# A change to a kernel

A Trainium2 kernel in raw Bass. Each change is traced through the code before it is run; then its result is given, and at the end why.

## The inputs

From the reference program:

~~~python
kernel_name = 'mk_metaformer_d1_conv_nchw256_r4_a75307'
~~~

The reference program's inputs, by name, type and shape:

~~~text
x: float32 [32, 64, 56, 56]
L0_conv_weight: float32 [64, 64, 3, 3]
L0_conv_gamma: float32 [64]
L0_conv_beta: float32 [64]
L0_ffn_Wr: float32 [64, 8]
L0_ffn_br: float32 [8]
L0_ffn_W1: float32 [8, 64, 64]
L0_ffn_b1: float32 [8, 64]
L0_ffn_g1: float32 [8, 64]
L0_ffn_be1: float32 [8, 64]
L0_ffn_m1: float32 [8, 64]
L0_ffn_v1: float32 [8, 64]
L0_ffn_W2: float32 [8, 64, 64]
L0_ffn_b2: float32 [8, 64]
L0_ffn_g2: float32 [8, 64]
L0_ffn_be2: float32 [8, 64]
L0_ffn_m2: float32 [8, 64]
L0_ffn_v2: float32 [8, 64]
L0_ffn_Wo: float32 [8, 64, 64]
L0_ffn_bo: float32 [8, 64]
~~~

## The kernel

This version passes the check below. Parts that the changes do not touch are left out, as marked.

~~~python
from contextlib import ExitStack
import concourse.bass as bass
from concourse import mybir
F32 = mybir.dt.float32
F32R = mybir.dt.float32r
F16 = mybir.dt.float16
BF16 = mybir.dt.bfloat16
I32 = mybir.dt.int32
ALU = mybir.AluOpType
ACT = mybir.ActivationFunctionType
AX = mybir.AxisListType
P = 128
B, C, H, W = 32, 64, 56, 56
E = 8
PAIRS = E // 2
RP = H // 2
SLOTS = RP + 1
TAPS = 9
GA = 4
KG = RP // GA
XRING = 4
G = 4
BG = B // G
NG = BG * W
UNITS = G * PAIRS
LN_EPS, BN1_EPS, BNF_EPS = 1e-5, 1e-5, 1e-3
SHIFT = 0.125
EXP_MASK = 0x7F800000
SQRT2 = 2.0 ** 0.5
class Schedule:
    def __init__(self, t, split, low_by_vector, centre, var, inv, spread, norm, feat, stack, logits, exp, gate, wb, const):
        self.t, self.split, self.low_by_vector, self.centre = t, split, low_by_vector, centre
        self.var, self.inv, self.spread, self.norm, self.feat = var, inv, spread, norm, feat
        self.stack, self.logits, self.exp, self.gate, self.wb, self.const = stack, logits, exp, gate, wb, const
def slot_group(i):
    return (0 if i == 0 else KG * i + 1), KG * (i + 1) + 1
def metaformer_kernel(nc, x, cw, gamma, beta, Wr, br, W1, b1, g1, be1, m1, v1, W2, b2, g2, be2, m2, v2, Wo, bo, out):
    with ExitStack() as ctx:
        def sb(name, shape, dt, to=ctx):
            return to.enter_context(nc.sbuf_tensor(name, shape, dt))
        def sem(name):
            return ctx.enter_context(nc.semaphore(name))
        XIN_OVER = -(-B // SLOTS)
        y = sb("y", [P, RP, B, W], F16)
        ident = sb("ident", [P, P], F32)
        ones64 = sb("ones64", [P, P], F32)
        centre = sb("centre", [P, P], F32R)
        var_ones = sb("var_ones", [P, 32], F32)
        spread = sb("spread", [P, P], F32R)
        halves = sb("halves", [P, P], F32)
        convw = sb("convw", [P, 3, 2, P], BF16)
# ... lines 52 to 62 left out
        SCALE, OFFSET, SW = bn[:, 0:1], bn[:, 1:2], bn[:, 2:3]
# ... lines 64 to 91 left out
        xc = sb("xc", [P, G, NG], F32)
# ... lines 93 to 97 left out
        feat = sb("feat", [P, W], F32)
        stack = sb("stack", [P, 2, G, NG], F32R)
        gate = sb("gate", [W, 2, E], F32)
# ... lines 101 to 104 left out
        wb = sb("wb", [P, 2, PAIRS, 2, W], F32)
        gconst = sb("gconst", [P, 2, W], F32)
        ps = ctx.enter_context(nc.psum_tensor("ps", [P, 8, 512], F32))
        misc = ps[:, 7]
# ... lines 109 to 128 left out
        s_bn = sem("s_bn")
        x_loaded = sem("x_loaded")
        t_done = sem("t_done")
        clip_done = sem("clip_done")
        x1_done = sem("x1_done")
        ph_done = sem("ph_done")
        pl_done = [sem(f"pl_done{g}") for g in range(G)]
        centre_done = sem("centre_done")
        xc_done = sem("xc_done")
        var_done = sem("var_done")
        root_steps = sem("root_steps")
        root_done = sem("root_done")
        rs_done = sem("rs_done")
        d_rs = sem("d_rs")
        rb_full = sem("rb_full")
        rb_done = sem("rb_done")
        u_done = sem("u_done")
        shi_done = sem("shi_done")
        slo_done = sem("slo_done")
        feat_done = sem("feat_done")
        logits_done = sem("logits_done")
        gate_sub = sem("gate_sub")
        gate_exp = sem("gate_exp")
        gate_done = sem("gate_done")
        wb_full = sem("wb_full")
        wb_done = sem("wb_done")
        g_full = sem("g_full")
        g_done = sem("g_done")
        x1g_done = sem("x1g_done")
        d_feat = sem("d_feat")
        d_gate = sem("d_gate")
        z1_full = [sem(f"z1_full{i}") for i in range(2)]
# ... lines 161 to 168 left out
        stored = [[sem(f"stored{i}_{g}") for g in range(G)] for i in range(2)]
        RING2, RINGA, RINGS = 2, GA, 2 * GA
        x_pairs = x.rearrange("b c (k two) w -> b c k two w", two=2)
        N_CW, N_W2, N_FFN = 4, 4, 21
        FOLD_VAR = 4
        FOLD_TMP = 23
        FOLD_ALL = 36
        FOLD_DVE = 7
        DVE_SPREAD = 12
        HALVES = 2 * UNITS
        STEADY = Schedule(
            t=(1, 3, 7, 9),
            split=(3, 5, 9, 11),
            low_by_vector=(),
            centre=(5, 7, 11, 13),
            var=15,
            inv=17,
            spread=(20, 21, 22, 23),
            norm=(21, 21, 23, 23),
            feat=(23, 23, 25, 25),
            stack=(25, 29, 35, 39),
            logits=27, exp=28, gate=29, wb=31, const=33)
        AHEAD = Schedule(t=(0, 0, 0, 0), split=(1, 2, 3, 4), low_by_vector=(0, 1, 2, 3), centre=(2, 3, 4, 5), var=6, inv=7,
                         spread=(8, 9, 10, 11), norm=(8, 9, 10, 11), feat=(9, 10, 11, 12), stack=(12, 15, 35, 39),
                         logits=13, exp=13, gate=14, wb=15, const=33)
        LAST_AHEAD = 15
        AT_CONST = (2, 3, 8, 9)
        def groups_at(when, h):
            return [g for g in range(G) if when[g] == h]
        def x1_low(ops, eng, q, s, g):
            eng.wait_ge(ph_done, G * q + g + 1)
            ops.tensor_tensor(pl[:, g % 2, :], o[:, s, BG * g:BG * g + BG, :].rearrange("p b w -> p (b w)"),
                              ph[:, g % 2, :].bitcast(F32), ALU.subtract).then_inc(pl_done[g], 1)
        def body_of_chunks(eng, chunk):
            chunk(0, 0, 0, True, False)
            with eng.Fori(0, RP // 2 - 1) as j:
                chunk(2 * j + 1, 1, j, False, False)
                chunk(2 * j + 2, 0, j + 1, False, False)
            chunk(RP - 1, 1, RP // 2 - 1, False, True)
        def prep_half(prep, k, s, j, last, half):
            if not last:
                prep(STEADY, k + 1, 1 - s, j + s, half)
            prep(STEADY, k, s, j, half + HALVES)
        def body_of_images(eng, image, between=lambda: None):
            with eng.Fori(0, B // XRING - 1) as r:
                for i in range(XRING):
                    image(XRING * r + i, i, r, 0)
            between()
            for i in range(XRING):
                image(B - XRING + i, i, B // XRING - 1, XRING - 1 - i)
        with nc.Block() as block:
            @block.sync
            def _(sp):
                for s in stored[0] + stored[1]:
                    sp.sem_inc(s, 16)
                for h in range(2):
                    sp.dma_start(cwt[64 * h:64 * h + 64], cw).then_inc(s_cw, 16)
                    sp.dma_start(gb[64 * h:64 * h + 64, 0:1], gamma.rearrange("(c o) -> c o", o=1)).then_inc(s_cw, 16)
                def load_image(b, slot):
                    xb = x_pairs[b] if isinstance(b, int) else x_pairs[bass.ds(b, 1)].rearrange("o c k t w -> (o c) k t w")
                    sp.dma_start(xa[0:64, slot, 1:SLOTS, :], xb[:, :, 1, :]).then_inc(s_xa[slot], 16)
                    sp.dma_start(xa[64:128, slot, 0:RP, :], xb[:, :, 0, :]).then_inc(s_xa[slot], 16)
                sp.wait_ge(s_zero, 1)
                for b in range(XRING):
                    load_image(b, b)
                with sp.Fori(0, B // XRING - 1) as r:
                    for i in range(XRING):
                        sp.wait_ge(a_split, XRING * r + i + 1)
                        load_image(XRING * r + XRING + i, i)
                def load_chunk(q):
                    xq = x[:, :, bass.ds(2 * q, 2), :] if not isinstance(q, int) else x[:, :, 2 * q:2 * q + 2, :]
                    for h in range(2):
                        sp.dma_start(xin[64 * h:64 * h + 64], xq[:, :, h, :].rearrange("b c w -> c b w")).then_inc(x_loaded, 16)
                sp.wait_ge(a_split, B - XRING + XIN_OVER)
                load_chunk(0)
                sp.wait_ge(x1_done, G + RING2)
                load_chunk(1)
                def store(k, s, g):
                    images = slice(BG * g, BG * g + BG)
                    oq = out[images, :, bass.ds(2 * k, 2), :] if not isinstance(k, int) else out[images, :, 2 * k:2 * k + 2, :]
                    sp.wait_ge(out_done, G * k + g + 2)
                    for h in range(2):
                        sp.dma_start(oq[:, :, h, :].rearrange("b c w -> c b w"),
                                     o[64 * h:64 * h + 64, s, images]).then_inc(stored[s][g], 16)
                def chunk(k, s, loads):
                    store(k, s, 0)
                    if loads:
                        sp.wait_ge(x1_done, G * k + 2 * G + RING2)
                        load_chunk(k + 2)
                    for g in range(1, G):
                        store(k, s, g)
                with sp.Fori(0, RP // 2 - 1) as j:
                    for s in range(2):
                        chunk(2 * j + s, s, True)
                chunk(RP - 2, 0, False)
                chunk(RP - 1, 1, False)
                for s in stored[0] + stored[1]:
                    sp.wait_ge(s, 32 * (RP // 2) + 16)
            @block.gpsimd
            def _(pool):
                for s, n in ((x1_done, RING2), (u_done, G)):
                    pool.sem_inc(s, n)
                nc.gpsimd.memset(ident[:], 0.0).then_inc(s_const, 1)
                nc.gpsimd.memset(halves[:], 0.0).then_inc(s_const, 1)
                nc.gpsimd.memset(ones64[:], 0.0)
                nc.gpsimd.memset(var_ones[:], 0.0)
                nc.gpsimd.memset(tmp[:, 0:P], 0.0).then_inc(s_const, 1)
                pool.wait_ge(s_const, 3)
                nc.gpsimd.affine_select(out=ident[:], in_=ident[:], compare_op=ALU.not_equal, fill=1.0, base=0,
                                        pattern=[[-1, P]], channel_multiplier=1).then_inc(s_const, 1)
                for n, base in enumerate((0, C, -C)):
                    pool.wait_ge(s_const, 4 + n)
                    nc.gpsimd.affine_select(out=halves[:], in_=halves[:], compare_op=ALU.not_equal, fill=0.5, base=base,
                                            pattern=[[-1, P]], channel_multiplier=1).then_inc(s_const, 1)
                for h in range(2):
                    pool.wait_ge(s_const, 7 + h)
                    nc.gpsimd.memset(ones64[64 * h:64 * h + 64, 64 * h:64 * h + 64], 1.0 / C).then_inc(s_const, 1)
                for h in range(2):
                    pool.wait_ge(s_const, 9 + h)
                    nc.gpsimd.memset(var_ones[64 * h:64 * h + 64, h:h + 1], 1.0 / C).then_inc(s_const, 1)
                for g in range(G):
                    pool.wait_ge(s_const, 11 + g)
                    nc.gpsimd.affine_select(out=tmp[:, 0:P].rearrange("p (h m) -> p h m", h=2), in_=tmp[:, 0:P].rearrange("p (h m) -> p h m", h=2),
                                            compare_op=ALU.not_equal, fill=-0.5, base=-32 * g,
                                            pattern=[[-1, 2], [0, C]], channel_multiplier=1).then_inc(s_const, 1)
                dma = pool.dma_start
                for i, vec in enumerate((g1, v1, b1, m1, be1, g2, v2)):
                    dma(rows[:, i, :], vec.rearrange("(o e) h -> o (e h)", o=1).broadcast_to([P, E * C])).then_inc(s_ffn, 16)
# ... lines 297 to 303 left out
                for h in range(2):
                    dma(brb[:, h, :], br.rearrange("(o e) -> o e", o=1).broadcast_to([W, E])).then_inc(s_ffn, 16)
                pool.wait_ge(s_zero, 2)
                for h in range(2):
                    dma(wr[64 * h:64 * h + 64, h, :], Wr).then_inc(s_ffn, 16)
# ... lines 309 to 311 left out
                T = nc.gpsimd
                count = [0]
                def step(ins):
                    count[0] += 1
                    ins.then_inc(f_pool, 1)
                    pool.wait_ge(f_pool, count[0])
                def inverse_root(var, first):
                    step(T.tensor_tensor(var, var, first, ALU.mult))
                    step(T.tensor_tensor(var, var, first, ALU.mult))
                    step(T.tensor_scalar(var, var, -0.5, 1.5, ALU.mult, ALU.add))
                    step(T.tensor_tensor(first, first, var, ALU.mult))
                r1 = lambda i: rows[:, i, :]
                c1 = lambda i: cols[:, i, :]
                pool.wait_ge(s_ffn, 16 * N_FFN)
                pool.wait_ge(s_dve, DVE_SPREAD)
                step(T.tensor_scalar(r1(1), r1(1), BNF_EPS, None, ALU.add))
                step(T.tensor_scalar(r1(6), r1(6), BNF_EPS, None, ALU.add))
                step(T.tensor_scalar(c1(1), c1(1), BNF_EPS, None, ALU.add))
                step(T.tensor_tensor(r1(2), r1(2), r1(3), ALU.subtract))
                step(T.tensor_tensor(c1(2), c1(2), c1(3), ALU.subtract))
                step(T.tensor_scalar(wr[:], wr[:], 1.0 / B, None, ALU.mult))
                pool.wait_ge(f_act, 6)
                inverse_root(r1(1), r1(3))
                inverse_root(c1(1), c1(5))
                inverse_root(r1(6), tmp[:])
                step(T.tensor_tensor(r1(6), tmp[:], r1(5), ALU.mult))
                step(T.tensor_tensor(c1(1), c1(5), c1(0), ALU.mult))
                step(T.tensor_tensor(r1(1), r1(3), r1(0), ALU.mult))
                step(T.tensor_tensor(r1(2), r1(2), r1(1), ALU.mult))
                step(T.tensor_tensor(tmp[:], wraw[:].rearrange("p e h -> p (e h)"), r1(1), ALU.mult))
                step(T.tensor_tensor(r1(2), r1(2), r1(4), ALU.add))
                step(T.tensor_tensor(c1(2), c1(2), c1(1), ALU.mult))
                step(T.tensor_tensor(bias2[:], c1(2), c1(4), ALU.add))
                step(T.tensor_scalar(negb2[:], bias2[:], -1.0, None, ALU.mult))
                for q in range(PAIRS):
                    for h in range(2):
                        half = slice(64 * h, 64 * h + 64)
                        step(T.tensor_copy(c2sel[half, q, 2 * q + h:2 * q + h + 1], bias2[half, q:q + 1]))
                w2f = w2raw[:].rearrange("p q m -> p (q m)")
                pool.wait_ge(s_w2, 16 * N_W2)
                step(T.tensor_tensor(w2f, w2f, r1(6), ALU.mult))
                def x1(q, s, j, g):
                    if g == 0:
                        pool.wait_ge(x_loaded, 32 * q + 32)
                    pool.wait_ge(stored[s][g], 32 * j + 16)
                    pool.wait_ge(clip_done, G * q + g + 1)
                    og = o[:, s, BG * g:BG * g + BG, :]
                    nc.gpsimd.tensor_tensor(og, xin[:, BG * g:BG * g + BG, :],
                                            t[:, g].rearrange("p (b w) -> p b w", w=W), ALU.add).then_inc(x1_done, 1)
                def norm(q, g):
                    pool.wait_ge(rb_done, G * q + g + 1)
                    nc.gpsimd.tensor_tensor(xc[:, g], xc[:, g], t[:, g], ALU.mult).then_inc(u_done, 1)
                def add_const(k, s, g):
                    if g == 0:
                        pool.wait_ge(g_done, k + 2)
                    og = o[:, s, BG * g:BG * g + BG, :]
                    nc.gpsimd.tensor_tensor(og, og, gconst[:, s:s + 1, :].broadcast_to([P, BG, W]), ALU.add).then_inc(x1g_done, 1)
                def prep(at, q, s, j, h):
                    for g in groups_at(at.split, h):
                        if g not in at.low_by_vector:
                            x1_low(nc.gpsimd, pool, q, s, g)
                    for g in groups_at(at.t, h):
                        x1(q, s, j, g)
                    for g in groups_at(at.norm, h):
                        norm(q, g)
                def chunk(k, s, j, first, last):
                    for n in range(UNITS):
                        unit = UNITS * k + n
                        prep_half(prep, k, s, j, last, 2 * n)
                        if n == 0:
                            pool.wait_ge(wb_done, k + 1)
                        pool.wait_ge(relu1_done, unit + 2)
                        nc.gpsimd.tensor_tensor(v[:, n % 2, 1].rearrange("p (b w) -> p b w", w=W),
                                                v[:, n % 2, 1].rearrange("p (b w) -> p b w", w=W),
                                                wb[:, s, n % PAIRS, 1:2, :].broadcast_to([P, BG, W]),
                                                ALU.mult).then_inc(v1_done, 1)
                        for g in groups_at(AT_CONST, n):
                            add_const(k, s, g)
                        prep_half(prep, k, s, j, last, 2 * n + 1)
                for h in range(LAST_AHEAD + 1):
                    prep(AHEAD, 0, 0, 0, h)
                body_of_chunks(pool, chunk)
            @block.tensor
            def _(pe):
                for s, n in ((a_conv, RINGS), (centre_done, RING2), (z2_full[0], RING2), (z2_full[1], RING2), (l3_done, RING2)):
                    pe.sem_inc(s, n)
                mm = nc.tensor.matmul
                pe.wait_ge(s_act, 2)
# ... lines 400 to 404 left out
                def centre_image(b, i):
                    pe.wait_ge(a_split, b + 1)
                    for g in range(GA):
                        lo, hi = slot_group(g)
                        pe.wait_ge(a_signed, GA * b + g + 1)
                        at = ps[:, g, 0:(hi - lo) * W]
                        mm(at, centre[:], xhi[:, i % 2, lo:hi, :], start=True, stop=False)
                        mm(at, centre[:], xlo[:, i % 2, lo:hi, :], start=False, stop=True).then_inc(a_centred, 1)
                def conv_image(b, i):
                    for g in range(GA):
                        pe.wait_ge(a_signed, GA * b + g + 1 + RINGA)
                        pe.wait_ge(a_kept, GA * b + g + 1)
                        at = ps[:, GA + g, 0:KG * W]
                        for kx in range(3):
                            for nxt in range(2):
                                last = mm(at, convw[:, kx, nxt, :], sgn[:, i % 2, KG * g + nxt:KG * g + nxt + KG, kx:kx + W],
                                          start=(kx + nxt == 0), stop=(kx + nxt == 3))
                        last.then_inc(a_conv, 1)
                pe.wait_ge(s_act, 3)
                centre_image(0, 0)
                def image(b, i, r, left):
                    if not isinstance(b, int) or left:
                        centre_image(b + 1, i + 1)
                    conv_image(b, i)
# ... lines 429 to 434 left out
                def layer1(k, n):
                    unit, g, q = UNITS * k + n, n // PAIRS, n % PAIRS
                    if q == 0:
                        pe.wait_ge(slo_done, G * k + g + 1 + G)
                    for par in range(2):
                        pe.wait_ge(hlo_done[par], unit + 1)
                        at = ps[:, 2 * (n % 2) + par, 0:NG]
                        mm(at, w1hi[:, P * q:P * q + P], stack[:, par, g, :], start=True, stop=False)
                        mm(at, w1lo[:, P * q:P * q + P], stack[:, par, g, :], start=False, stop=True).then_inc(z1_full[par], 1)
                def layer2(k, n):
                    unit, q = UNITS * k + n, n % PAIRS
                    for par in range(2):
                        pe.wait_ge(hlo_done[par], unit + 1 + RING2)
                        pe.wait_ge((v0_done, relu1_done)[par], unit + 1)
                        at = ps[:, 4 + par, 0:NG]
                        mm(at, w2hi[:, q, :], hhi[:, n % 2, par, :], start=True, stop=False)
                        mm(at, w2lo[:, q, :], hhi[:, n % 2, par, :], start=False, stop=False)
                        mm(at, w2hi[:, q, :], hlo[:, n % 2, par, :], start=False, stop=True).then_inc(z2_full[par], 1)
                def layer3(k, n):
                    unit, g, q = UNITS * k + n, n // PAIRS, n % PAIRS
                    pe.wait_ge(v0_done, unit + 2)
                    pe.wait_ge(v1_done, unit + 1)
                    if q == 0:
                        pe.wait_ge(out_done, G * k + g + 1)
                    for par in range(2):
                        last = mm(ps[64 * par:64 * par + 64, 6, 0:NG], wo[:, q, :], v[:, n % 2, par, :],
                                  start=(q == 0), stop=(q == PAIRS - 1))
                    last.then_inc(l3_done, 1)
                def prep(at, q, s, j, h):
                    for g in groups_at(at.centre, h):
                        pe.wait_ge(pl_done[g], q + 1)
                        pe.wait_ge(xc_done, G * q + g + 1)
                        if g == 0:
                            pe.wait_ge(g_done, q + 1)
                        mm(misc[:, 0:NG], centre[:], ph[:, g % 2, :], start=True, stop=False)
                        mm(misc[:, 0:NG], centre[:], pl[:, g % 2, :], start=False, stop=True).then_inc(centre_done, 1)
                    if h == at.var:
                        pe.wait_ge(xc_done, G * q + G + 1)
                        for g in range(G):
                            last = mm(misc[32 * g:32 * g + 32, 0:NG], var_ones[:], t[:, g, :], start=True, stop=True)
                        last.then_inc(var_done, 1)
                    for g in groups_at(at.spread, h):
                        if g == 0:
                            pe.wait_ge(rs_done, q + 1)
                        else:
                            pe.wait_ge(rb_done, G * q + g)
                        r = slice(32 * g, 32 * g + 32)
                        mm(misc[:, 0:NG], spread[r, :], rhi[r, :], start=True, stop=False)
                        mm(misc[:, 0:NG], spread[r, :], rlo[r, :], start=False, stop=True).then_inc(rb_full, 1)
                    if h == at.logits:
                        pe.wait_ge(feat_done, q + 1)
                        pe.wait_ge(rb_done, G * q + G)
                        mm(misc[0:W, 0:2 * E], feat[:], wr[:].rearrange("p a e -> p (a e)"), start=True, stop=True).then_inc(logits_done, 1)
                    if h == at.wb:
                        pe.wait_ge(gate_done, q + 1)
                        for pair in range(PAIRS):
                            for par in range(2):
                                col = (2 * pair + par) * W
                                for half in range(2):
                                    e = 2 * pair + half
                                    mm(misc[64 * half:64 * half + 64, col:col + W], gate_w[:, par, e:e + 1].broadcast_to([P, C]),
                                       ident[:, 0:W], start=True, stop=True)
                        mm(misc[0:2 * E, NG:NG + W], gate_w[:].rearrange("p a e -> p (a e)"), ident[:, 0:W],
                           start=True, stop=True).then_inc(wb_full, 1)
                    if h == at.const:
                        pe.wait_ge(wb_done, q + 1)
                        mm(misc[:, 0:W], expert_const[:], wT[:], start=True, stop=True).then_inc(g_full, 1)
                def chunk(k, s, j, first, last):
                    for n in range(UNITS):
                        if n + 1 < UNITS:
                            layer1(k, n + 1)
                        elif not last:
                            layer1(k + 1, 0)
                        prep_half(prep, k, s, j, last, 2 * n)
                        layer2(k, n)
                        prep_half(prep, k, s, j, last, 2 * n + 1)
                        if n:
                            layer3(k, n - 1)
                        elif not first:
                            layer3(k - 1, UNITS - 1)
                    if last:
                        layer3(k, UNITS - 1)
                for h in range(AHEAD.logits):
                    prep(AHEAD, 0, 0, 0, h)
                pe.wait_ge(f_pool, FOLD_ALL)
                for q in range(PAIRS):
                    last = mm(ps[0:2 * E, 3, 0:C], c2sel[:, q, :], wo[:, q, :], start=(q == 0), stop=(q == PAIRS - 1))
                last.then_inc(s_pe, 1)
                pe.wait_ge(f_dve, FOLD_DVE)
                for h in range(AHEAD.logits, LAST_AHEAD + 1):
                    if h == AHEAD.wb:
                        layer1(0, 0)
                    prep(AHEAD, 0, 0, 0, h)
                body_of_chunks(pe, chunk)
            @block.scalar
            def _(act):
                for s, n in ((a_signed, RINGA), (a_kept, RINGA), (relu1_done, 1), (xc_done, 1), (g_done, 1)):
                    act.sem_inc(s, n)
                A = nc.scalar.activation
                act.wait_ge(s_dve, 6)
                A(bn[:, 8:9], bn[:, 7:8], ACT.Sqrt, scale=1.0 / (C * TAPS - 1)).then_inc(s_act, 1)
                A(cwsign[:, :, 1:4, :], cwt[0:64].rearrange("p ci ky kx -> p kx ky ci"), ACT.Sign).then_inc(s_act, 1)
                act.preload_act_table_set("natural_log_exp_and_others")
                act.wait_ge(s_pe, 1)
                A(convw[:, 0:2].rearrange("p k a m -> p (k a m)"), ps[:, 0, :], ACT.Copy)
                A(convw[:, 2].rearrange("p a m -> p (a m)"), ps[:, 1, 0:256], ACT.Copy).then_inc(s_act, 1)
                def sign_image(b, i):
                    act.wait_ge(a_conv, GA * b + GA)
                    for g in range(GA):
                        lo, hi = slot_group(g)
                        act.wait_ge(a_centred, GA * b + g + 1)
                        A(sgn[:, i % 2, lo:hi, 1:W + 1], ps[:, g, 0:(hi - lo) * W].rearrange("p (k w) -> p k w", w=W),
                          ACT.Sign).then_inc(a_signed, 1)
                def keep_image(b):
                    for g in range(GA):
                        act.wait_ge(a_conv, GA * b + g + 1 + RINGS)
                        yb = y[:, KG * g:KG * g + KG, b, :] if isinstance(b, int) else \
                            y[:, KG * g:KG * g + KG, bass.ds(b, 1), :].rearrange("p k o w -> p (k o) w")
                        A(yb, ps[:, GA + g, 0:KG * W].rearrange("p (k w) -> p k w", w=W), ACT.Copy).then_inc(a_kept, 1)
                act.wait_ge(s_zero, 2)
                sign_image(0, 0)
                def image(b, i, r, left):
                    if not isinstance(b, int) or left:
                        sign_image(b + 1, i + 1)
                    keep_image(b)
                def fold_roots():
                    act.wait_ge(f_pool, FOLD_VAR)
                    count = 0
                    for var, first in ((rows[:, 1, :], rows[:, 3, :]), (cols[:, 1, :], cols[:, 5, :]), (rows[:, 6, :], tmp[:])):
                        A(first, var, ACT.Ln).then_inc(f_act, 1)
                        act.wait_ge(f_act, count + 1)
                        A(first, first, ACT.Exp, scale=-0.5).then_inc(f_act, 1)
                        count += 2
# ... lines 568 to 572 left out
                def relu_hi(k, n):
                    unit = UNITS * k + n
                    for par in range(2):
                        act.wait_ge(z1_full[par], unit + 1)
                        act.wait_ge(z2_full[par], unit + 1)
                        A(hhi[:, n % 2, par, :], ps[:, 2 * (n % 2) + par, 0:NG], ACT.Relu).then_inc(hhi_done[par], 1)
                def relu1(k, n):
                    unit = UNITS * k + n
                    act.wait_ge(z2_full[1], unit + 1 + RING2)
                    act.wait_ge(l3_done, unit + 1)
                    A(v[:, n % 2, 1, :], ps[:, 5, 0:NG], ACT.Relu, bias=bias2[:, n % PAIRS:n % PAIRS + 1]).then_inc(relu1_done, 1)
                def prep(at, q, s, j, h):
                    for g in groups_at(at.split, h):
                        act.wait_ge(x1_done, G * q + g + 1 + RING2)
                        act.wait_ge(centre_done, G * q + g + 1)
                        A(ph[:, g % 2, :], o[:, s, BG * g:BG * g + BG, :].rearrange("p b w -> p (b w)"), ACT.Copy).then_inc(ph_done, 1)
                    for g in groups_at(at.centre, h):
                        act.wait_ge(centre_done, G * q + g + 1 + RING2)
                        act.wait_ge(slo_done, G * q + g + 1)
                        A(t[:, g], misc[:, 0:NG], ACT.Square)
                        A(xc[:, g, :], misc[:, 0:NG], ACT.Copy).then_inc(xc_done, 1)
                    for g in groups_at(at.t, h):
                        act.wait_ge(u_done, G * q + g + 1)
                        yq = y[:, q, BG * g:BG * g + BG, :] if isinstance(q, int) else \
                            y[:, bass.ds(q, 1), BG * g:BG * g + BG, :].rearrange("p o b w -> p (o b) w")
                        A(t[:, g].rearrange("p (b w) -> p b w", w=W), yq, ACT.Identity, bias=OFFSET, scale=SCALE).then_inc(t_done, 1)
                    if h == at.var:
                        act.wait_ge(var_done, q + 1)
                        A(rs[:], misc[:, 0:NG], ACT.Ln, bias=LN_EPS).then_inc(root_steps, 1)
                        act.wait_ge(root_steps, 2 * q + 1)
                        A(rs[:], rs[:], ACT.Exp, scale=-0.5).then_inc(root_steps, 1)
                        act.wait_ge(root_steps, 2 * q + 2)
                        A(sq[:], rs[:], ACT.Square).then_inc(root_done, 1)
                    for g in groups_at(at.spread, h):
                        act.wait_ge(rb_full, G * q + g + 1)
                        A(t[:, g], misc[:, 0:NG], ACT.Copy).then_inc(rb_done, 1)
                    for g in groups_at(at.stack, h):
                        act.wait_ge(u_done, G * q + g + 1 + G)
                        for par in range(2):
                            half = slice(64 * par, 64 * par + 64)
                            A(stack[half, par, g, :], xc[half, g, :], ACT.Copy, bias=SHIFT).then_inc(shi_done, 1)
                    if h == at.exp:
                        act.wait_ge(gate_sub, q + 1)
                        A(gate_e[:], gate[:], ACT.Exp).then_inc(gate_exp, 1)
                    if h == at.wb:
                        act.wait_ge(wb_full, q + 1)
                        A(wT[:], misc[0:2 * E, NG:NG + W], ACT.Copy)
                        A(wb[:, s].rearrange("p a b w -> p (a b w)"), misc[:, 0:NG], ACT.Copy).then_inc(wb_done, 1)
                    if h == at.const:
                        act.wait_ge(g_full, q + 1)
                        A(gconst[:, s, :], misc[:, 0:W], ACT.Copy).then_inc(g_done, 1)
                def chunk(k, s, j, first, last):
                    for n in range(UNITS):
                        if n + 1 < UNITS:
                            relu_hi(k, n + 1)
                        elif not last:
                            relu_hi(k + 1, 0)
                        prep_half(prep, k, s, j, last, 2 * n)
                        relu1(k, n)
                        prep_half(prep, k, s, j, last, 2 * n + 1)
                act.wait_ge(s_bn, 1)
                for h in range(LAST_AHEAD + 1):
                    prep(AHEAD, 0, 0, 0, h)
                relu_hi(0, 0)
                body_of_chunks(act, chunk)
            @block.vector
            def _(dve):
                V = nc.vector
                for s, n in ((slo_done, G), (hlo_done[0], RING2), (hlo_done[1], RING2), (v0_done, 1), (out_done, 1)):
                    dve.sem_inc(s, n)
                V.memset(xa[:, :, 0:1, :], 0.0)
                V.memset(xa[:, :, RP:SLOTS, :], 0.0).then_inc(s_zero, 1)
# ... lines 645 to 651 left out
                def step(ins):
                    count[0] += 1
                    ins.then_inc(s_dve, 1)
                    dve.wait_ge(s_dve, count[0])
# ... lines 656 to 666 left out
                def fold_parts():
                    def then(ins):
                        folded[0] += 1
                        ins.then_inc(f_dve, 1)
                        dve.wait_ge(f_dve, folded[0])
# ... lines 672 to 681 left out
                    then(V.tensor_tensor(w2l, w2f, w2h.bitcast(F32), ALU.subtract))
                def split(b, i, r):
                    s4 = i % XRING
                    dve.wait_ge(s_xa[s4], 32 * (r + i // XRING) + 32)
                    if not (isinstance(b, int) and b < 2):
                        dve.wait_ge(a_centred, GA * b - GA)
                    V.tensor_copy(xhi[:, i % 2], xa[:, s4]).then_inc(a_hi, 1)
                    dve.wait_ge(a_hi, b + 1)
                    V.tensor_tensor(xlo[:, i % 2], xa[:, s4], xhi[:, i % 2].bitcast(F32), ALU.subtract).then_inc(a_split, 1)
                def image_stats(b):
                    for g in range(GA):
                        dve.wait_ge(a_kept, GA * b + g + 1 + RINGA)
                        k = slice(KG * g, KG * g + KG)
                        if isinstance(b, int):
                            yb, sb_ = y[:, k, b, :], stats[:, b, g, :]
                        else:
                            yb = y[:, k, bass.ds(b, 1), :].rearrange("p k o w -> p (k o) w")
                            sb_ = stats[:, bass.ds(b, 1), g, :].rearrange("p o s -> p (o s)")
                        last = V.bn_stats(sb_, yb)
                    last.then_inc(a_stats, 1)
# ... lines 702 to 711 left out
                def image(b, i, r, left):
                    if not isinstance(b, int) or left >= 2:
                        split(b + 2, i + 2, r)
                    image_stats(b)
# ... lines 716 to 724 left out
                V.scalar_tensor_tensor(out=bn[:, 5:6], in0=bn[:, 14:15], scalar=bn[:, 14:15], in1=bn[:, 5:6],
                                       op0=ALU.mult, op1=ALU.add).then_inc(a_stats, 1)
                dve.wait_ge(s_pe, 3)
                V.tensor_scalar(bn[:, 13:14], ps[:, 0, 1:2], SW, None, ALU.mult).then_inc(d_bn, 1)
                dve.wait_ge(d_bn, 1)
                V.tensor_scalar(bn[:, 10:11], var, SW, BN1_EPS, ALU.mult, ALU.add).then_inc(a_stats, 1)
                dve.wait_ge(s_act, 4)
                V.reciprocal(bn[:, 15:16], bn[:, 11:12]).then_inc(d_bn, 1)
                dve.wait_ge(d_bn, 2)
                V.tensor_scalar(bn[:, 14:15], bn[:, 15:16], SW, None, ALU.mult).then_inc(d_bn, 1)
                dve.wait_ge(d_bn, 3)
                V.tensor_scalar(SCALE, bn[:, 14:15], gb[:, 0:1], None, ALU.mult).then_inc(d_bn, 1)
                dve.wait_ge(d_bn, 4)
                V.tensor_scalar(bn[:, 14:15], mean, SCALE, None, ALU.mult).then_inc(d_bn, 1)
                dve.wait_ge(d_bn, 5)
                V.tensor_tensor(OFFSET, gb[:, 1:2], bn[:, 14:15], ALU.subtract).then_inc(s_bn, 1)
                def relu_lo(k, n, par):
                    dve.wait_ge(hhi_done[par], UNITS * k + n + 1)
                    V.scalar_tensor_tensor(out=hlo[:, n % 2, par, :], in0=ps[:, 2 * (n % 2) + par, 0:NG], scalar=0.0,
                                           in1=hhi[:, n % 2, par, :].bitcast(F32), op0=ALU.max, op1=ALU.subtract).then_inc(hlo_done[par], 1)
                def v0(k, s, n):
                    unit, q = UNITS * k + n, n % PAIRS
                    if n == 0:
                        dve.wait_ge(wb_done, k + 1)
                    dve.wait_ge(z2_full[0], unit + 1 + RING2)
                    dve.wait_ge(l3_done, unit + 1)
                    V.scalar_tensor_tensor(out=v[:, n % 2, 0, :].rearrange("p (b w) -> p b w", w=W),
                                           in0=ps[:, 4, 0:NG].rearrange("p (b w) -> p b w", w=W), scalar=negb2[:, q:q + 1],
                                           in1=wb[:, s, q, 0:1, :].broadcast_to([P, BG, W]),
                                           op0=ALU.max, op1=ALU.mult).then_inc(v0_done, 1)
                def add_out(k, s, g):
                    dve.wait_ge(l3_done, UNITS * k + PAIRS * g + PAIRS + RING2)
                    dve.wait_ge(x1g_done, G * k + g + 1)
                    og = o[:, s, BG * g:BG * g + BG, :].rearrange("p b w -> p (b w)")
                    V.tensor_tensor(og, ps[:, 6, 0:NG], og, ALU.add).then_inc(out_done, 1)
                GATE_STEPS, RS_STEPS = 4, 3
                def prep(at, q, s, j, h):
                    for g in groups_at(at.t, h):
                        dve.wait_ge(t_done, G * q + g + 1)
                        V.tensor_scalar(t[:, g, :], t[:, g, :], 1.0, -1.0, ALU.min, ALU.max).then_inc(clip_done, 1)
                    for g in groups_at(at.split, h):
                        if g in at.low_by_vector:
                            x1_low(V, dve, q, s, g)
                    if h == at.inv:
                        dve.wait_ge(root_done, q + 1)
                        V.scalar_tensor_tensor(out=sq[:], in0=misc[:, 0:NG], scalar=LN_EPS, in1=sq[:],
                                               op0=ALU.add, op1=ALU.mult).then_inc(d_rs, 1)
                        dve.wait_ge(d_rs, RS_STEPS * q + 1)
                        V.scalar_tensor_tensor(out=rs[:], in0=sq[:], scalar=-3.0, in1=rs[:],
                                               op0=ALU.add, op1=ALU.mult).then_inc(d_rs, 1)
                        dve.wait_ge(d_rs, RS_STEPS * q + 2)
                        V.tensor_copy(rhi[:], rs[:]).then_inc(d_rs, 1)
                        dve.wait_ge(d_rs, RS_STEPS * q + 3)
                        V.tensor_tensor(rlo[:], rs[:], rhi[:].bitcast(F32), ALU.subtract).then_inc(rs_done, 1)
                    for g in groups_at(at.feat, h):
                        dve.wait_ge(u_done, G * q + g + 1 + G)
                        V.tensor_reduce(feat4[:, g, :], xc[:, g, :].rearrange("p (b w) -> p w b", w=W), AX.X, ALU.add).then_inc(d_feat, 1)
                        if g == G - 1:
                            dve.wait_ge(d_feat, G * q + G)
                            V.tensor_reduce(feat[:], feat4[:].rearrange("p g w -> p w g"), AX.X, ALU.add).then_inc(feat_done, 1)
                    for g in groups_at(at.stack, h):
                        for par in range(2):
                            half = slice(64 * par, 64 * par + 64)
                            other = slice(64 - 64 * par, 128 - 64 * par)
                            dve.wait_ge(shi_done, 2 * (G * q + g) + par + 1)
                            last = V.scalar_tensor_tensor(out=stack[other, par, g, :], in0=xc[half, g, :], scalar=SHIFT,
                                                          in1=stack[half, par, g, :].bitcast(F32), op0=ALU.add, op1=ALU.subtract)
                        last.then_inc(slo_done, 1)
                    if h == at.logits:
                        dve.wait_ge(logits_done, q + 1)
                        V.tensor_tensor(gate[:].rearrange("p a e -> p (a e)"), misc[0:W, 0:2 * E], brb[:].rearrange("p a e -> p (a e)"), ALU.add).then_inc(d_gate, 1)
                        dve.wait_ge(d_gate, GATE_STEPS * q + 1)
                        V.tensor_reduce(gate_s[:, :, 0:1], gate[:], AX.X, ALU.max).then_inc(d_gate, 1)
                        dve.wait_ge(d_gate, GATE_STEPS * q + 2)
                        V.tensor_tensor(gate[:], gate[:], gate_s[:, :, 0:1].broadcast_to([W, 2, E]), ALU.subtract).then_inc(gate_sub, 1)
                    if h == at.gate:
                        dve.wait_ge(gate_exp, q + 1)
                        V.tensor_reduce(gate_s[:, :, 0:1], gate_e[:], AX.X, ALU.add).then_inc(d_gate, 1)
                        dve.wait_ge(d_gate, GATE_STEPS * q + 3)
                        V.reciprocal(gate_s[:, :, 1:2], gate_s[:, :, 0:1]).then_inc(d_gate, 1)
                        dve.wait_ge(d_gate, GATE_STEPS * q + 4)
                        V.tensor_tensor(gate_w[0:W], gate_e[:], gate_s[:, :, 1:2].broadcast_to([W, 2, E]), ALU.mult).then_inc(gate_done, 1)
                def chunk(k, s, j, first, last):
                    for n in range(UNITS):
                        ahead = (k, n + 1) if n + 1 < UNITS else (k + 1, 0)
                        if not (last and n + 1 == UNITS):
                            relu_lo(*ahead, 0)
                        v0(k, s, n)
                        if not (last and n + 1 == UNITS):
                            relu_lo(*ahead, 1)
                        if n == 0 and not first:
                            add_out(k - 1, 1 - s, G - 1)
                        elif n and n % PAIRS == 0:
                            add_out(k, s, n // PAIRS - 1)
                        prep_half(prep, k, s, j, last, 2 * n)
                        prep_half(prep, k, s, j, last, 2 * n + 1)
                    if last:
                        add_out(k, s, G - 1)
# ... lines 823 to 835 left out
_INS = ["x", "L0_conv_weight", "L0_conv_gamma", "L0_conv_beta", "L0_ffn_Wr", "L0_ffn_br", "L0_ffn_W1", "L0_ffn_b1",
        "L0_ffn_g1", "L0_ffn_be1", "L0_ffn_m1", "L0_ffn_v1", "L0_ffn_W2", "L0_ffn_b2", "L0_ffn_g2", "L0_ffn_be2",
        "L0_ffn_m2", "L0_ffn_v2", "L0_ffn_Wo", "L0_ffn_bo"]
def kernel(**inputs):
# ... lines 840 to 844 left out
    for name in _INS:
        a = _np.ascontiguousarray(inputs[name])
        arrays[f"in_{name}"] = a
        args.append(nc.dram_tensor(f"in_{name}", a.shape, mybir.dt.from_np(a.dtype), kind="ExternalInput").ap())
    args.append(nc.dram_tensor("out", (B, C, H, W), F32, kind="ExternalOutput").ap())
# ... lines 850 to 853 left out
~~~

## The check

Each version is built for the chip and then run in the instruction-level simulator with its race detector on. The run must end, and the outputs must be finite and agree with the reference within bounds. A version can fail by a data race, a semaphore race, a deadlock, NaN or inf, wrong values, a read of memory that it has not written, or a refusal by the build. The simulator fills memory that was never written with NaN and refuses most reads of bytes that still belong to an earlier tile.

## Change 1, to the kernel above

~~~diff
--- before.py
+++ after.py
@@ -28,9 +28,11 @@
 EXP_MASK = 0x7F800000
 SQRT2 = 2.0 ** 0.5
 class Schedule:
-    def __init__(self, t, split, low_by_vector, centre, var, inv, spread, norm, feat, stack, logits, exp, gate, wb, const):
+    def __init__(self, t, split, low_by_vector, centre, var, inv, spread, norm, norm_by_vector, feat, stack,
+                 logits, exp, gate, wb, const):
         self.t, self.split, self.low_by_vector, self.centre = t, split, low_by_vector, centre
-        self.var, self.inv, self.spread, self.norm, self.feat = var, inv, spread, norm, feat
+        self.var, self.inv, self.spread, self.norm = var, inv, spread, norm
+        self.norm_by_vector, self.feat = norm_by_vector, feat
         self.stack, self.logits, self.exp, self.gate, self.wb, self.const = stack, logits, exp, gate, wb, const
 def slot_group(i):
     return (0 if i == 0 else KG * i + 1), KG * (i + 1) + 1
@@ -141,8 +143,8 @@
         rs_done = sem("rs_done")
         d_rs = sem("d_rs")
         rb_full = sem("rb_full")
-        rb_done = sem("rb_done")
-        u_done = sem("u_done")
+        rb_done = [sem(f"rb_done{g}") for g in range(G)]
+        u_done = [sem(f"u_done{g}") for g in range(G)]
         shi_done = sem("shi_done")
         slo_done = sem("slo_done")
         feat_done = sem("feat_done")
@@ -185,11 +187,13 @@
             inv=17,
             spread=(20, 21, 22, 23),
             norm=(21, 21, 23, 23),
+            norm_by_vector=(),
             feat=(23, 23, 25, 25),
             stack=(25, 29, 35, 39),
             logits=27, exp=28, gate=29, wb=31, const=33)
         AHEAD = Schedule(t=(0, 0, 0, 0), split=(1, 2, 3, 4), low_by_vector=(0, 1, 2, 3), centre=(2, 3, 4, 5), var=6, inv=7,
-                         spread=(8, 9, 10, 11), norm=(8, 9, 10, 11), feat=(9, 10, 11, 12), stack=(12, 15, 35, 39),
+                         spread=(8, 9, 10, 11), norm=(8, 9, 10, 11),
+                         norm_by_vector=(0, 1, 2, 3), feat=(9, 10, 11, 12), stack=(12, 15, 35, 39),
                          logits=13, exp=13, gate=14, wb=15, const=33)
         LAST_AHEAD = 15
         AT_CONST = (2, 3, 8, 9)
@@ -266,7 +270,7 @@
                     sp.wait_ge(s, 32 * (RP // 2) + 16)
             @block.gpsimd
             def _(pool):
-                for s, n in ((x1_done, RING2), (u_done, G)):
+                for s, n in ((x1_done, RING2), *((u, 1) for u in u_done)):
                     pool.sem_inc(s, n)
                 nc.gpsimd.memset(ident[:], 0.0).then_inc(s_const, 1)
                 nc.gpsimd.memset(halves[:], 0.0).then_inc(s_const, 1)
@@ -359,8 +363,8 @@
                     nc.gpsimd.tensor_tensor(og, xin[:, BG * g:BG * g + BG, :],
                                             t[:, g].rearrange("p (b w) -> p b w", w=W), ALU.add).then_inc(x1_done, 1)
                 def norm(q, g):
-                    pool.wait_ge(rb_done, G * q + g + 1)
-                    nc.gpsimd.tensor_tensor(xc[:, g], xc[:, g], t[:, g], ALU.mult).then_inc(u_done, 1)
+                    pool.wait_ge(rb_done[g], q + 1)
+                    nc.gpsimd.tensor_tensor(xc[:, g], xc[:, g], t[:, g], ALU.mult).then_inc(u_done[g], 1)
                 def add_const(k, s, g):
                     if g == 0:
                         pool.wait_ge(g_done, k + 2)
@@ -373,7 +377,8 @@
                     for g in groups_at(at.t, h):
                         x1(q, s, j, g)
                     for g in groups_at(at.norm, h):
-                        norm(q, g)
+                        if g not in at.norm_by_vector:
+                            norm(q, g)
                 def chunk(k, s, j, first, last):
                     for n in range(UNITS):
                         unit = UNITS * k + n
@@ -476,14 +481,19 @@
                     for g in groups_at(at.spread, h):
                         if g == 0:
                             pe.wait_ge(rs_done, q + 1)
+                        elif g - 1 in at.norm_by_vector:
+                            pe.wait_ge(u_done[g - 1], q + 2)
                         else:
-                            pe.wait_ge(rb_done, G * q + g)
+                            pe.wait_ge(rb_done[g - 1], q + 1)
                         r = slice(32 * g, 32 * g + 32)
                         mm(misc[:, 0:NG], spread[r, :], rhi[r, :], start=True, stop=False)
                         mm(misc[:, 0:NG], spread[r, :], rlo[r, :], start=False, stop=True).then_inc(rb_full, 1)
                     if h == at.logits:
                         pe.wait_ge(feat_done, q + 1)
-                        pe.wait_ge(rb_done, G * q + G)
+                        if G - 1 in at.norm_by_vector:
+                            pe.wait_ge(u_done[G - 1], q + 2)
+                        else:
+                            pe.wait_ge(rb_done[G - 1], q + 1)
                         mm(misc[0:W, 0:2 * E], feat[:], wr[:].rearrange("p a e -> p (a e)"), start=True, stop=True).then_inc(logits_done, 1)
                     if h == at.wb:
                         pe.wait_ge(gate_done, q + 1)
@@ -592,7 +602,7 @@
                         A(t[:, g], misc[:, 0:NG], ACT.Square)
                         A(xc[:, g, :], misc[:, 0:NG], ACT.Copy).then_inc(xc_done, 1)
                     for g in groups_at(at.t, h):
-                        act.wait_ge(u_done, G * q + g + 1)
+                        act.wait_ge(u_done[g], q + 1)
                         yq = y[:, q, BG * g:BG * g + BG, :] if isinstance(q, int) else \
                             y[:, bass.ds(q, 1), BG * g:BG * g + BG, :].rearrange("p o b w -> p (o b) w")
                         A(t[:, g].rearrange("p (b w) -> p b w", w=W), yq, ACT.Identity, bias=OFFSET, scale=SCALE).then_inc(t_done, 1)
@@ -604,10 +614,11 @@
                         act.wait_ge(root_steps, 2 * q + 2)
                         A(sq[:], rs[:], ACT.Square).then_inc(root_done, 1)
                     for g in groups_at(at.spread, h):
-                        act.wait_ge(rb_full, G * q + g + 1)
-                        A(t[:, g], misc[:, 0:NG], ACT.Copy).then_inc(rb_done, 1)
+                        if g not in at.norm_by_vector:
+                            act.wait_ge(rb_full, G * q + g + 1)
+                            A(t[:, g], misc[:, 0:NG], ACT.Copy).then_inc(rb_done[g], 1)
                     for g in groups_at(at.stack, h):
-                        act.wait_ge(u_done, G * q + g + 1 + G)
+                        act.wait_ge(u_done[g], q + 2)
                         for par in range(2):
                             half = slice(64 * par, 64 * par + 64)
                             A(stack[half, par, g, :], xc[half, g, :], ACT.Copy, bias=SHIFT).then_inc(shi_done, 1)
@@ -776,8 +787,12 @@
                         V.tensor_copy(rhi[:], rs[:]).then_inc(d_rs, 1)
                         dve.wait_ge(d_rs, RS_STEPS * q + 3)
                         V.tensor_tensor(rlo[:], rs[:], rhi[:].bitcast(F32), ALU.subtract).then_inc(rs_done, 1)
+                    for g in groups_at(at.spread, h):
+                        if g in at.norm_by_vector:
+                            dve.wait_ge(rb_full, G * q + g + 1)
+                            V.tensor_tensor(xc[:, g], xc[:, g], misc[:, 0:NG], ALU.mult).then_inc(u_done[g], 1)
                     for g in groups_at(at.feat, h):
-                        dve.wait_ge(u_done, G * q + g + 1 + G)
+                        dve.wait_ge(u_done[g], q + 2)
                         V.tensor_reduce(feat4[:, g, :], xc[:, g, :].rearrange("p (b w) -> p w b", w=W), AX.X, ALU.add).then_inc(d_feat, 1)
                         if g == G - 1:
                             dve.wait_ge(d_feat, G * q + G)
~~~

### Trace

**Step 1. The hunks in order.**
- `Schedule` gains the field `norm_by_vector`.
- `rb_done` and `u_done` each become a list of G = 4 semaphores, one per group.
- `STEADY` gets `norm_by_vector=()`, and `AHEAD` gets `(0, 1, 2, 3)`.
- The gpsimd prime changes from `u_done` += 4 to each `u_done[g]` += 1.
- Pool `norm` waits on `rb_done[g]` at `q + 1` and increments `u_done[g]`. Pool `prep` skips it for groups in `norm_by_vector`.
- Tensor `spread` and `logits` wait on `u_done` at `q + 2` or on `rb_done` at `q + 1`, depending on `norm_by_vector`.
- Scalar `t` waits for `u_done[g]` at `q + 1`, and `stack` waits at `q + 2`. The copy from `misc` (PSUM bank 7) to `t[:, g]` is skipped for groups in `norm_by_vector`.
- Vector gains a product `xc[:, g]` times `misc[:, 0:NG]`, incrementing `u_done[g]`, and `feat` waits for `u_done[g]` at `q + 2`.

**Step 2. Build questions.** Both `Schedule` calls pass keywords and both supply the new field. `*((u, 1) for u in u_done)` unpacks legally inside the tuple. Six more semaphores are added. The printed names come to well under a hundred, and the Trainium skill's overview gives 256 per core, so space is unlikely to bind. No buffer grows. The remaining uses of `rb_done` and `u_done` in the printed code are all indexed. The left-out lines of the engine blocks cannot be checked for further uses.

**Step 3. Is the new Vector operand legal?** `V.tensor_tensor(xc[:, g], xc[:, g], misc[:, 0:NG], ALU.mult)` has one SBUF input and one PSUM input, and writes F32 SBUF. The Trainium skill's PSUM page allows VectorE at most one tensor input from PSUM, and this instruction has exactly one. NG = 8 * 56 = 448, which fits in the 512 floats of bank 7. All operands start at partition 0. The operand is legal.

**Step 4. Priming run by hand for q = 0.** Each `u_done[g]` starts at 1.
- Scalar `t` at h = 0 waits for `u_done[g]` at 1, which the prime meets.
- The spread for g = 0 on tensor waits for `rs_done` at 1 and increments `rb_full` to 1.
- Vector at h = 8 waits for `rb_full` at 1, multiplies, and raises `u_done[0]` to 2.
- Tensor at h = 9, g = 1, waits for `u_done[0]` at `q + 2` = 2, so bank 7 is not rewritten before the Vector read completes.
- The same holds to g = 3, leaving `rb_full` = 4 and every `u_done[g]` = 2. Logits at h = 13 waits for `u_done[3]` at 2, which is reached.

**Step 5. Is `xc` written before Vector multiplies it, and are the in-place results ordered?** Scalar writes `xc` with `.then_inc(xc_done, 1)`. Tensor's variance waits for `xc_done` at `G * q + G + 1` = 5, which is the prime of 1 plus four. `var_done` then leads to scalar's `root_done`, and that to Vector's `inv`, so Vector starts after all four copies. The reader `feat` on the same engine waits for `u_done[g]` at 2, which the product itself raises. Scalar `stack` at h = 12 and 15 waits for the same value. This closes without a race.

**Step 6. Can two increments of `u_done[g]` be confused?** The prime is on gpsimd and the first product's increment is on Vector. Vector's product depends, through `centre_done`, `pl_done` and `ph_done`, on `x1_done` from gpsimd's `x1`, which gpsimd issues after its prime. Also, `t_done` itself needs `u_done[g]` at 1, so the prime has already landed before any product. The value 2 can only mean prime plus product.

**Step 7. `rb_done` after the preamble.** The only printed increment is in scalar `prep`:
`if g not in at.norm_by_vector:` … `.then_inc(rb_done[g], 1)`.
Under `AHEAD` all four groups are in the tuple, so no increment happens for q = 0. The scalar primes are `a_signed`, `a_kept`, `relu1_done`, `xc_done` and `g_done`. The gpsimd, tensor, vector and sync primes do not name `rb_done` either. Hence every `rb_done[g]` is 0 when `body_of_chunks` starts.

Does a later call repeat q = 0 with `STEADY` over the spread halves? `prep_half` calls `prep(STEADY, k, s, j, half + HALVES)` with HALVES = 2 * 16 = 32, so for k = 0 it covers h = 32 to 63. `spread=(20, 21, 22, 23)` is outside that range. No increment for q = 0 comes from there.

**Step 8. The first steady trip, k = 0, preparing q = 1.** `chunk(0, 0, 0, True, False)` calls `prep(STEADY, 1, 1, 0, half)` for halves 0 to 31.
- Halves 1 to 17: scalar `t` waits for `u_done[g]` at 2, which holds from step 4. `split`, `centre`, `var` and `inv` do not use the changed semaphores.
- Half 20: tensor g = 0 waits for `rs_done` at 2 and raises `rb_full` to 5. Scalar waits for `rb_full` at 4 * 1 + 0 + 1 = 5, copies into `t[:, 0]`, and raises `rb_done[0]` from 0 to 1.
- Half 21: tensor g = 1 is not in the empty tuple, so it runs `pe.wait_ge(rb_done[g - 1], q + 1)`, meaning `rb_done[0]` at 2. The value is 1.
- Half 21 on gpsimd: `norm(1, 0)` runs `pool.wait_ge(rb_done[g], q + 1)`, also `rb_done[0]` at 2.

**Step 9. Can anything raise `rb_done[0]` to 2?** The next increment is scalar's copy for q = 2 in chunk k = 1. Before that, scalar at half 21 of k = 0 waits for `rb_full` at 6, and that comes from tensor's g = 1 matmuls, which sit behind the stuck wait. Tensor waits on scalar, scalar waits on tensor, and gpsimd waits on the same count. Vector later stops at half 23 on `u_done[0]` at 3, which only gpsimd's `norm` would supply. Sync stops at a store waiting for `out_done`. The cycle is closed and independent of timing.

**Step 10. Was the old count sound?** Formerly scalar incremented the single `rb_done` four times in the preamble, so for q = 1, g = 0 the wait of `G * q + g + 1` = 5 matched. The new counts `q + 1` assume one increment per chunk including chunk 0, and chunk 0's now goes only to `u_done`. The mismatch is therefore real and permanent: after chunk q, `rb_done[g]` can be at most q.

**Step 11. Remaining places, briefly.** `t[:, g]` keeps the squares through the `AHEAD` spread, and its next writer waits for `u_done[g]` at 2, raised after the `rb_full` that follows the variance matmuls. PE matmuls complete in program order, so that reuse is closed. No data race is met before half 21 of chunk 0.

**Step 12. Weighing.** The preamble should run correctly. In the first chunk, tensor and gpsimd should both block on `rb_done[0]` reaching 2 while it stands at 1. This happens on every schedule, ahead of any stored final result. The forecast is a deadlock.

Verdict before the run: it deadlocks (chance of passing: 2 in 100).

### Result

The version deadlocked.

~~~text
DeadlockException: Deadlock detected!
simulate(): machine quiescent with 20 timeline(s) still parked — deadlock:
  core 0 I-1661: parked on SemWait { wait: SyncWait { sync_type: semaphore, id: 141, ant_name: Some("rb_done0"), wait_mode: sem_ge_imm, wait_value: Some(2), wait_reg: None }, receive_overhead_ns: 29 }
  core 0 I-3607: parked on SemWait { wait: SyncWait { sync_type: semaphore, id: 140, ant_name: Some("rb_full"), wait_mode: sem_ge_imm, wait_value: Some(6), wait_reg: None }, receive_overhead_ns: 8 }
  core 0 I-5064: parked on SemWait { wait: SyncWait { sync_type: semaphore, id: 165, ant_name: Some("hhi_done0"), wait_mode: sem_ge_imm, wait_value: Some(13), wait_reg: None }, receive_overhead_ns: 7 }
  core 0 I-552: parked on SemWait { wait: SyncWait { sync_type: semaphore, id: 141, ant_name: Some("rb_done0"), wait_mode: sem_ge_imm, wait_value: Some(2), wait_reg: None }, receive_overhead_ns: 35 }
[cut]
~~~

## Trying a fix

Steps 7 to 10 found this fault: `rb_done0` is awaited at 2 by I-1661 and I-552 while it holds 1, and I-3607 awaits `rb_full` at 6. A repair can supply each semaphore's missing count; one prime on scalar serves all three `q + 1` waits.

~~~diff
--- before.py
+++ after.py
@@ -539,5 +539,5 @@
             @block.scalar
             def _(act):
-                for s, n in ((a_signed, RINGA), (a_kept, RINGA), (relu1_done, 1), (xc_done, 1), (g_done, 1)):
+                for s, n in ((a_signed, RINGA), (a_kept, RINGA), (relu1_done, 1), (xc_done, 1), (g_done, 1), *((r, 1) for r in rb_done)):
                     act.sem_inc(s, n)
                 A = nc.scalar.activation
~~~

With the prime, the copy for chunk q raises `rb_done[g]` to `q + 1` for every q from 1, so the steady waits match, and no q = 0 code waits on it. Prime and copies share the scalar engine, so none overtakes. The next copy follows, through `u_done` and `rb_full`, the waits on the current one. The risk is a fault in the later chunks that the deadlock hid, but the steady data path is otherwise unchanged. Chance of passing: 93 in 100.

The patched version passed the check.

The run confirms the arithmetic: with the prime every steady wait is met, and no fault behind the deadlock showed in later chunks; the patched version was not run on a chip. It cures the fault, adds no cross-engine order and gives up no part of the change. Lowering the three `rb_done` waits to `q` would also do. The prime covers all groups unconditionally, so it fits only while `AHEAD` lists all four.

## Why change 1 failed

The rule that decides the case, from the code, is that a `wait_ge` threshold must be reachable by the prime plus the increments that do not themselves depend on that wait having passed. The Trainium skill's page on debugging hangs lists unsatisfiable semaphore waits as a cause, so a chip would hang too (not run). The kernel before the change was protected because scalar raised the single `rb_done` four times in the preamble.

The trace in hindsight. Step 8 decided it, on the count established in step 7.

Step 9 is false in "Vector later stops at half 23 on `u_done[0]` at 3". Scalar sticks at half 21, in n = 10, after `relu_hi(k, 11)`, so `hhi_done[0]` is 12. At n = 11 Vector calls `relu_lo(*ahead, 0)` before halves 22 and 23, and that waits for 12 + 1 = 13, as the message prints. It never reaches half 23.

Step 12 is false in "ahead of any stored final result". By the code, Vector runs `add_out(k, s, n // PAIRS - 1)` at n = 4 and n = 8, before the stall at n = 10, so `out_done` reaches 3 and sync's stores of groups 0 and 1 of chunk 0 are issued first.

Step 2 left open whether unseen lines use the two names. The failing run got past the build, which settles that the added semaphores fit, and the patched version passed with those lines as they are.

To carry over. When one counting semaphore is split per group and some increments move to another semaphore in a preamble schedule, recount each new semaphore from its prime through the first steady trip, since its `q + 1` waits still assume the preamble's increment.
